# PSUM bank assignment and PE waits for the expert down-projection, its transposes and the residual add while one FFN stream runs alone

A Trainium2 kernel in raw Bass, reviewed for correctness before it was run.

## The reference

~~~python
import numpy as np
import jax
import jax.numpy as jnp
def _softmax(x, axis=-1):
    return jax.nn.softmax(x, axis=axis)
def _gelu(x):
    return jax.nn.gelu(x, approximate=True)
def _silu(x):
    return jax.nn.silu(x)
def _sigmoid(x):
    return jax.nn.sigmoid(x)
def _layernorm(x, axis=-1, eps=1e-05):
    m = jnp.mean(x, axis=axis, keepdims=True)
    v = jnp.var(x, axis=axis, keepdims=True)
    return (x - m) / jnp.sqrt(v + eps)
def _scatter_add(tgt, idx, src, axis=0):
    return tgt.at[idx].add(src)
def _segment_sum(src, seg, n):
    return jax.ops.segment_sum(src, seg, n)
kernel_name = 'mk_macaron_d1_jaxref_r8_930874'
def setup_inputs(seed: int=0):
    np.random.seed(seed)
    _w = jnp.asarray
    def _L0_attn_setup():
        import jax, jax.numpy as jnp
        import numpy as np
        DIM = 128
        HEADS = 16
        HEAD_DIM = DIM // HEADS
        ROPE_BASE = 500000.0
        SCALE = HEAD_DIM ** (-0.5)
        def _rope_cos_sin(T, dtype=jnp.float32):
            inv_freq = 1.0 / ROPE_BASE ** (jnp.arange(0, HEAD_DIM, 2, dtype=jnp.float32) / HEAD_DIM)
            t = jnp.arange(T, dtype=jnp.float32)
            freqs = t[:, None] * inv_freq[None, :]
            emb = jnp.concatenate([freqs, freqs], axis=-1)
            return (jnp.cos(emb).astype(dtype), jnp.sin(emb).astype(dtype))
        def _rotate_half(x):
            x1, x2 = jnp.split(x, 2, axis=-1)
            return jnp.concatenate([-x2, x1], axis=-1)
        def _apply_rope(x, cos, sin):
            return x * cos + _rotate_half(x) * sin
        key = jax.random.key(seed)
        k1, k2, k3 = jax.random.split(key, 3)
        B, T = (4, 512)
        x = jax.random.normal(k1, (B, T, DIM), dtype=jnp.float32)
        W_qkv = jax.random.normal(k2, (DIM, 3 * DIM), dtype=jnp.float32) * DIM ** (-0.5)
        W_out = jax.random.normal(k3, (DIM, DIM), dtype=jnp.float32) * DIM ** (-0.5)
        return {'x': x, 'W_qkv': W_qkv, 'W_out': W_out}
    _L0_attn_in = _L0_attn_setup()
    def _L0_ffn_setup():
        import jax, jax.numpy as jnp
        import numpy as np
        N_EMBD = 128
        EXPERT_SIZES = [(4, 128), (4, 256)]
        TOP_K = 2
        B, S = (1, 256)
        WIDTHS = []
        for count, size in EXPERT_SIZES:
            WIDTHS += [size] * count
        OFFSETS = np.concatenate([[0], np.cumsum(WIDTHS)]).astype(np.int64)
        E = len(WIDTHS)
        TOTAL_W = int(OFFSETS[-1])
        MAX_W = max(WIDTHS)
        def _stack_experts(w1, w2):
            W1e, W2e = ([], [])
            for e in range(E):
                off, wd = (int(OFFSETS[e]), WIDTHS[e])
                pad = MAX_W - wd
                W1e.append(jnp.pad(w1[:, off:off + wd], ((0, 0), (0, pad))))
                W2e.append(jnp.pad(w2[off:off + wd, :], ((0, pad), (0, 0))))
            return (jnp.stack(W1e), jnp.stack(W2e))
        key = jax.random.key(seed)
        k1, k2, k3, k4 = jax.random.split(key, 4)
        x = jax.random.normal(k1, (B, S, N_EMBD), jnp.float32)
        router_w = jax.random.normal(k2, (E, N_EMBD), jnp.float32) * 0.02
        w1 = jax.random.truncated_normal(k3, -3.0, 3.0, (N_EMBD, TOTAL_W), jnp.float32) * 0.02
        w2 = jax.random.truncated_normal(k4, -3.0, 3.0, (TOTAL_W, N_EMBD), jnp.float32) * 0.02
        return {'x': x, 'router_w': router_w, 'w1': w1, 'w2': w2}
    _L0_ffn_in = _L0_ffn_setup()
    _d = {'L0_attn_x': _L0_attn_in['x'], 'L0_attn_W_qkv': _L0_attn_in['W_qkv'], 'L0_attn_W_out': _L0_attn_in['W_out'], 'L0_ffn_router_w': _L0_ffn_in['router_w'], 'L0_ffn_w1': _L0_ffn_in['w1'], 'L0_ffn_w2': _L0_ffn_in['w2']}
    _x0 = _d['L0_attn_x']
    _d['L0_attn_x'] = jax.random.normal(jax.random.fold_in(jax.random.key(seed), 1), (32, 256, 128), dtype=_x0.dtype)
    del _x0
    return _d
def reference(L0_attn_x, L0_attn_W_qkv, L0_attn_W_out, L0_ffn_router_w, L0_ffn_w1, L0_ffn_w2):
    def _L0_attn_ref(x, W_qkv, W_out):
        import jax, jax.numpy as jnp
        import numpy as np
        DIM = 128
        HEADS = 16
        HEAD_DIM = DIM // HEADS
        ROPE_BASE = 500000.0
        SCALE = HEAD_DIM ** (-0.5)
        def _rope_cos_sin(T, dtype=jnp.float32):
            inv_freq = 1.0 / ROPE_BASE ** (jnp.arange(0, HEAD_DIM, 2, dtype=jnp.float32) / HEAD_DIM)
            t = jnp.arange(T, dtype=jnp.float32)
            freqs = t[:, None] * inv_freq[None, :]
            emb = jnp.concatenate([freqs, freqs], axis=-1)
            return (jnp.cos(emb).astype(dtype), jnp.sin(emb).astype(dtype))
        def _rotate_half(x):
            x1, x2 = jnp.split(x, 2, axis=-1)
            return jnp.concatenate([-x2, x1], axis=-1)
        def _apply_rope(x, cos, sin):
            return x * cos + _rotate_half(x) * sin
        B, T, D = x.shape
        H, hd = (HEADS, HEAD_DIM)
        qkv = (x @ W_qkv).reshape(B, T, 3, H, hd).transpose(2, 0, 3, 1, 4)
        q, k, v = (qkv[0], qkv[1], qkv[2])
        cos, sin = _rope_cos_sin(T, q.dtype)
        q = _apply_rope(q, cos, sin)
        k = _apply_rope(k, cos, sin)
        q_feat = jax.nn.elu(q * SCALE) + 1.0
        k_feat = jax.nn.elu(k) + 1.0
        kv = jnp.einsum('bhtd,bhtv->bhdv', k_feat, v)
        k_sum = k_feat.sum(axis=2)
        denom = jnp.maximum(jnp.einsum('bhtd,bhd->bht', q_feat, k_sum), 1e-06)
        out = jnp.einsum('bhtd,bhdv->bhtv', q_feat, kv) / denom[..., None]
        out = out.transpose(0, 2, 1, 3).reshape(B, T, D)
        return out @ W_out
    def _L0_ffn_ref(x, router_w, w1, w2):
        import jax, jax.numpy as jnp
        import numpy as np
        N_EMBD = 128
        EXPERT_SIZES = [(4, 128), (4, 256)]
        TOP_K = 2
        B, S = (1, 256)
        WIDTHS = []
        for count, size in EXPERT_SIZES:
            WIDTHS += [size] * count
        OFFSETS = np.concatenate([[0], np.cumsum(WIDTHS)]).astype(np.int64)
        E = len(WIDTHS)
        TOTAL_W = int(OFFSETS[-1])
        MAX_W = max(WIDTHS)
        def _stack_experts(w1, w2):
            W1e, W2e = ([], [])
            for e in range(E):
                off, wd = (int(OFFSETS[e]), WIDTHS[e])
                pad = MAX_W - wd
                W1e.append(jnp.pad(w1[:, off:off + wd], ((0, 0), (0, pad))))
                W2e.append(jnp.pad(w2[off:off + wd, :], ((0, pad), (0, 0))))
            return (jnp.stack(W1e), jnp.stack(W2e))
        b, s, d = x.shape
        xf = x.reshape(-1, d)
        logits = xf @ router_w.T
        probs = jax.nn.sigmoid(logits.astype(jnp.float32))
        topw, sel = jax.lax.top_k(probs, TOP_K)
        topw = topw / (topw.sum(-1, keepdims=True) + 1e-20)
        topw = topw.astype(x.dtype)
        onehot = sel[:, :, None] == jnp.arange(E)[None, None, :]
        combine = jnp.sum(topw[:, :, None] * onehot, axis=1)
        W1e, W2e = _stack_experts(w1, w2)
        h = jnp.einsum('td,edw->tew', xf, W1e)
        h = jnp.square(jax.nn.relu(h))
        y = jnp.einsum('tew,ewd->ted', h, W2e)
        out = jnp.einsum('ted,te->td', y, combine)
        return out.reshape(b, s, d)
    x = L0_attn_x
    x = x + 0.5 * _L0_ffn_ref(_layernorm(x, axis=-1), L0_ffn_router_w, L0_ffn_w1, L0_ffn_w2)
    x = x + _L0_attn_ref(_layernorm(x, axis=-1), L0_attn_W_qkv, L0_attn_W_out)
    x = x + 0.5 * _L0_ffn_ref(_layernorm(x, axis=-1), L0_ffn_router_w, L0_ffn_w1, L0_ffn_w2)
    return x
_drawn_inputs = setup_inputs
def setup_inputs(seed=0):
    import zlib
    import numpy as np
    out = dict(_drawn_inputs(seed))
    spreads = {}
    factors = {'L0_ffn_router_w': 5.616, 'L0_ffn_w1': 5.345, 'L0_ffn_w2': 4.917}
    for name, (base, spread) in spreads.items():
        noise = np.random.default_rng([zlib.crc32(name.encode()), seed]).standard_normal(out[name].shape)
        drawn = base * np.exp(spread * noise) if base else spread * noise
        out[name] = jnp.asarray(drawn.astype(out[name].dtype))
    for name, factor in factors.items():
        out[name] = (out[name] * factor).astype(out[name].dtype)
    return out
~~~

## The kernel before

This version passed the check below.

Parts that the change does not touch are left out, as marked.

~~~python
from contextlib import ExitStack
import numpy as np
import concourse.bass as bass
from concourse import mybir
F32 = mybir.dt.float32
F32R = mybir.dt.float32r
ALU = mybir.AluOpType
ACT = mybir.ActivationFunctionType
AX = mybir.AxisListType
B, T, D = 32, 256, 128
P = 128
RT = T // P
BG = 2
TG = BG * RT
NTOK = TG * P
NG = B // BG
NT = B * RT
HEADS, HD = 16, 8
HALF = HD // 2
WIDTHS = [128] * 4 + [256] * 4
EXP = len(WIDTHS)
WTOT = sum(WIDTHS)
NC = WTOT // P
CQ = NC // TG
STAGE = NC // 2
PLACES = 2 * NC
DOWN_BEHIND = 9
EXPERT = [e for e, w_ in enumerate(WIDTHS) for _ in range(w_ // P)]
TOPK = 2
PAD = 96
PIECES = [(0, 2), (2, 4), (4, 6), (6, 8)]
PIECE_FROM = [sum(WIDTHS[:e0]) // P for e0, _ in PIECES]
PIECE_TO = [sum(WIDTHS[:e1]) // P for _, e1 in PIECES]
TINY = 1.2e-38
ROOT_CUT = 2e-19
KVW = D + HEADS
ROPE_BASE = 500000.0
EPS = 1e-5
SHIFT = 5
T_FIRST, T_LAST = -3, NG + SHIFT
# ... lines 41 to 55 left out
def first(v):
    return v.c if isinstance(v, Step) else v
def last(v):
    return v.last if isinstance(v, Step) else v
def value(v):
    return v.value if isinstance(v, Step) else v
def due(v):
    assert (first(v) > 0) == (last(v) > 0)
    return first(v) > 0
def live(n):
    return first(n) >= 0 and last(n) < NG
def first_time(stream, n):
    return stream and not isinstance(n, Step) and n == 0
def done(n):
    if last(n) <= 0:
        return 0
    if first(n) >= NG:
        return NG
    assert first(n) >= 0 and last(n) <= NG
    return n
def pipeline(eng, iteration):
    for t in range(T_FIRST, T_LAST + 1):
        iteration(t, t % 2)
def constant_columns():
# ... lines 80 to 85 left out
    swapped = (np.arange(D) + D // 2) % D
    scale = np.float32(HD ** -0.5)
    tok = (RT * np.arange(P)[None, :] + np.arange(RT)[:, None]).ravel()
    head_qk = (np.arange(D) % (D // 2)) // HALF
    head_v = np.arange(D) // HD
    parts = {
        "ident": np.eye(P),
        "expert": np.broadcast_to(np.arange(EXP)[None, :], (P, EXP)),
        "cos_q": cos_k[tok].T * scale,
        "sin_q": (sin_k[tok].T * scale)[swapped],
        "cos_k": cos_k.reshape(P, RT * D),
        "sin_k": sin_k.reshape(P, RT * D),
# ... lines 98 to 105 left out
CONST, WHERE = constant_columns()
def build(nc, x_in, wqkv, wout, router, w1, w2, const, out, rows):
    ctx = ExitStack()
    with ctx:
        def sb(name, shape, dt=F32):
            return ctx.enter_context(nc.sbuf_tensor(name, shape, dt))
        def sem(name):
            return ctx.enter_context(nc.semaphore(name))
        FFN = ("f1", "f2")
        STREAMS = ("f1", "at", "f2")
# ... lines 116 to 160 left out
        cw_sum = {s: sb(f"cw_sum_{s}", [P, 1]) for s in FFN}
        yT = sb("yT", [P, NTOK])
        qb, eq = sb("qb", [P, BG, T]), sb("eq", [P, BG, T])
        qf = sb("qf", [P, NTOK])
# ... lines 165 to 184 left out
        bank = [ctx.enter_context(nc.psum_tensor(f"bank{i}", [P, 512], F32)) for i in range(8)]
        tp = bank[0]
        hp = bank[1:3]
        yp = {"f1": bank[3], "f2": bank[4]}
        a0, a1, a2 = bank[5:8]
        q_sum = a0[:].rearrange("p (b t) -> p b t", b=BG)
# ... lines 191 to 213 left out
        s_odds = per("odds", FFN)
        s_prob = per("prob", FFN)
        s_best = per("best", FFN)
        s_which = per("which", FFN)
        s_tot = per("tot", FFN)
        s_rtot = per("rtot", FFN)
        s_cw = per("cw", FFN)
        s_cwt = per("cwt", FFN)
        s_chosen = per("chosen", FFN)
        s_root = per("root", FFN)
        s_pick = per("pick", FFN)
        s_gt = per("gt", FFN)
        s_ct = per("ct", FFN)
        s_gr = per("gr", FFN)
        s_gd = per("gd", FFN)
        s_ga = {s: [sem(f"s_ga_{s}{h}") for h in range(len(PIECES))] for s in FFN}
        s_p1 = per("p1", FFN)
        s_z = per("z", FFN)
        s_sq = per("sq", FFN)
        s_hhi = per("hhi", FFN)
        s_hlo = per("hlo", FFN)
        s_p2 = per("p2", FFN)
        s_yT = per("yT", FFN)
        s_y = per("y", FFN)
        s_x = per("x", FFN)
        names = "q qa qb xq eq qf kv ka kb v xk ek kf state kvm kvs nd den rden attn at atT y x2".split()
        A = {n: sem(f"s_a_{n}") for n in names}
        other = {"f1": "f2", "f2": "f1"}
        off = {"f1": 0, "f2": SHIFT}
        def turns(s, t):
            return done(t + 1 + (1 if s == "f2" else 0) - off[other[s]])
        def alone(s, t):
            return not live(t + 1 - SHIFT) if s == "f1" else not live(t + 2)
        def chunks(t, place, behind=0):
            out = []
            for s, start in (("f1", 0), ("f2", NC)):
                for back in range(2):
                    k = place + PLACES * back - start - behind
                    step = 2 if alone(s, t - back) else 1
                    n = t - back + 1 - off[s]
                    if live(n) and k % step == 0 and 0 <= k // step < NC:
                        out.append((s, n, k // step, back))
            return out
        x_dram = x_in.rearrange("b (p r) d -> p b (r d)", r=RT)
        o_dram = out.rearrange("b (p r) d -> p b (r d)", r=RT)
        x_rows = x_sb[:].rearrange("p (b r) d -> p b (r d)", r=RT)
        block = ctx.enter_context(nc.Block())
        @block.sync
        def _(sp):
            def load(n, u):
                g, before = value(n), value((n - u) * 8)
                if due((n - u) * 8):
                    sp.wait_ge(s_load[u], before)
                    sp.sem_inc(s_gate_sp, 1)
                sp.dma_start(x_rows[:, bass.ds(g * BG, BG), :], x_dram[:, bass.ds(g * BG, BG), :]) \
                    .then_inc(s_load[u], 16)
            def load_pairs(n, trips):
                with sp.Fori(0, trips) as i:
                    for u in range(2):
                        load(Step(i, 2, n + u, trips), u)
            def broadcast(s, n):
                if not live(n):
                    return
                made, read, written = value(n + 1), value(n * 16), value(n * 16 + 16)
                used = [value(n * NC - (NC - c)) for c in PIECE_TO]
                sp.wait_ge(s_gr[s], made)
                sp.sem_inc(s_gate_sp, 1)
# ... lines 281 to 286 left out
                sp.sem_inc(s_gate_sp, 1)
                if s == "f2" and not due(n):
                    sp.wait_ge(s_w1lo, 1)
                    sp.wait_ge(s_w2lo, 1)
# ... lines 291 to 298 left out
            def store(n):
                if not live(n):
                    return
                g, final = value(n), value(n + 1)
                sp.wait_ge(s_x["f2"], final)
                sp.sem_inc(s_gate_sp, 1)
                sp.dma_start(o_dram[:, bass.ds(g * BG, BG), :], x_rows[:, bass.ds(g * BG, BG), :]) \
                    .then_inc(s_store, 16)
            def iteration(t, par):
# ... lines 308 to 311 left out
                if first_time(True, t + 1):
                    load_pairs(10, NG // 2 - 5)
                if alone("f2", t - 2):
                    store(t - 1 - SHIFT)
                if not alone("f2", t - 1):
                    store(t - SHIFT)
            first_part = WHERE["expert"][1]
# ... lines 319 to 328 left out
            pipeline(sp, iteration)
            sp.wait_ge(s_store, NG * 16)
        @block.tensor
        def _(pe):
# ... lines 333 to 355 left out
                if not live(n):
                    return
                pe.wait_ge(s_gt[s], value(n + 1))
                tp_free(t, pos)
                nc.tensor.transpose(tp[0:EXP * TG, 0:P], g_tok[s][:].rearrange("p e k -> p (e k)"), ident) \
                    .then_inc(s_ct[s], 1)
            def logits(s, n):
                if not live(n):
                    return
                pe.wait_ge(s_xT[s], value(n + 1))
                if first_time(s == "f1", n):
                    pe.wait_ge(s_router, 16)
                for k in range(TG):
                    i = mm(tp[:, k * P:k * P + PAD], xT[s][:, k * P:(k + 1) * P], router_sb[:], start=True, stop=True)
                i.then_inc(s_logit[s], 1)
            def up(s, n, c, t, par):
                u = (par + 1 + off[s]) % 2
                if c == 0:
                    pe.wait_ge(s_lo[s], value(n + 1))
                    if first_time(s == "f1", n):
                        pe.wait_ge(s_w1lo, 1)
                if c < 2:
                    m = turns(s, t) * NC
                    if due(m):
                        pe.wait_ge(s_z[other[s]], value(m))
                m = n * NC + max(c - 1, 0)
                if due(m):
                    pe.wait_ge(s_z[s], value(m))
                w = slice(c * P, (c + 1) * P)
                o = hp[c % 2][:]
                mm(o, w1_hi[:, w], x_hi[s][u][:], start=True, stop=False)
                mm(o, w1_hi[:, w], x_lo[s][u][:], start=False, stop=False)
                mm(o, w1_lo[:, w], x_hi[s][u][:], start=False, stop=True).then_inc(s_p1[s], 1)
            def down(s, n, c, t0):
                pe.wait_ge(s_hlo[s], value(n * NC + c + 1))
                if c == 0:
                    if due(n):
                        if alone(s, t0 - 1):
                            pe.wait_ge(s_yT[s], value(n))
                        else:
                            pe.wait_ge(s_x[s], value(n))
                    if s == "f2" and not due(n):
                        pe.wait_ge(s_x["f1"], SHIFT)
                    if first_time(s == "f1", n):
                        pe.wait_ge(s_w2lo, 1)
                o = yp[s][:]
                mm(o, w2_hi[:, c, :], h_hi[:, c, :], start=(c == 0), stop=False)
                mm(o, w2_hi[:, c, :], h_lo[:, c, :], start=False, stop=False)
                i = mm(o, w2_lo[:, c, :], h_hi[:, c, :], start=False, stop=(c == NC - 1))
                if c % CQ == CQ - 1:
                    i.then_inc(s_p2[s], 1)
            def back(s, n, t0):
                if not live(n):
                    return
                pe.wait_ge(s_yT[s], value(n + 1))
                o = yp[s]
                if alone(s, t0):
                    o = yp[other[s]]
                    if due(n):
                        pe.wait_ge(s_x[s], value(n))
                    if s == "f2":
                        pe.wait_ge(s_x["f1"], NG)
                for k in range(TG):
                    i = nc.tensor.transpose(o[:, k * D:(k + 1) * D], yT[:, k * P:(k + 1) * P], ident)
                i.then_inc(s_y[s], 1)
            def quarter(t, j, par):
                for place in range(CQ * j, CQ * (j + 1)):
                    for s, n, c, ago in chunks(t, place):
                        up(s, n, c, t - ago, (par + ago) % 2)
                    for s, n, c, ago in chunks(t, place, DOWN_BEHIND):
                        down(s, n, c, t - ago)
            def split_product(o, parts):
                for k, (a, b) in enumerate(parts):
                    i = mm(o, a, b, start=(k == 0), stop=(k == len(parts) - 1))
                return i
            def q(n):
                if not live(n):
                    return
                pe.wait_ge(s_lo["at"], value(n + 1))
                if first_time(True, n):
                    pe.wait_ge(s_wa_lo, 1)
                if due(n):
                    pe.wait_ge(A["attn"], value(n))
                hi, lo = x_hi["at"][0][:], x_lo["at"][0][:]
                split_product(a0[:], [(wq_hi[:], hi), (wq_hi[:], lo), (wq_lo[:], hi)]).then_inc(A["q"], 1)
            def kv(n, b):
                if not live(n):
                    return
                if b == 0:
                    if due(n):
                        pe.wait_ge(A["x2"], value(n))
                else:
                    if due(n):
                        pe.wait_ge(A["atT"], value(n))
                for r in range(RT):
                    c = slice((b * RT + r) * P, (b * RT + r + 1) * P)
                    hi, lo = x_hi["at"][0][:, c], x_lo["at"][0][:, c]
                    i = split_product((a2, a1)[b][:, r * 2 * D:(r + 1) * 2 * D],
                                      [(hi, wkv_hi[:]), (lo, wkv_hi[:]), (hi, wkv_lo[:])])
                i.then_inc(A["kv"], 1)
            def state(n):
                if not live(n):
                    return
                pe.wait_ge(A["kf"], value(n + 1))
# ... lines 460 to 476 left out
                        i = mm((a2, a0)[b][:, r * 2 * D:r * 2 * D + KVW], qf[:, k * P:(k + 1) * P],
                               kvm[:, b, :], start=True, stop=True)
                i.then_inc(A["nd"], 1)
            def attn_transpose(n):
                if not live(n):
                    return
                pe.wait_ge(A["attn"], value(n + 1))
                for k in range(TG):
                    i = nc.tensor.transpose(a1[:, k * P:(k + 1) * P], attn[:, k, :], ident)
                i.then_inc(A["at"], 1)
            def out_proj(n):
                if not live(n):
                    return
                pe.wait_ge(A["atT"], value(n + 1))
                if first_time(True, n):
                    pe.wait_ge(s_wout, 16)
                for k in range(TG):
                    i = mm(a2[:, k * D:(k + 1) * D], attnT[:, k * P:(k + 1) * P], wout_sb[:], start=True, stop=True)
                i.then_inc(A["y"], 1)
            pe.wait_ge(s_ident, 16)
            def iteration(t, par):
                transpose("f1", t + 2, t, 0)
                quarter(t, 0, par)
                state(t - 2)
                logits("f1", t + 2)
                quarter(t, 1, par)
                weight_rows("f2", t + 1 - SHIFT, t, 1)
                attend(t - 2)
                quarter(t, 2, par)
                transpose("at", t - 1, t, 2)
                quarter(t, 3, par)
                attn_transpose(t - 2)
                if alone("f1", t - 1):
                    back("f1", t, t - 1)
                if not alone("f2", t - 1):
                    back("f2", t - SHIFT, t - 1)
                transpose("f2", t + 2 - SHIFT, t, 3)
                quarter(t, 4, par)
                out_proj(t - 2)
                q(t - 1)
                logits("f2", t + 2 - SHIFT)
                quarter(t, 5, par)
                weight_rows("f1", t + 2, t, 4)
                quarter(t, 6, par)
                kv(t - 1, 0)
                kv(t - 1, 1)
                quarter(t, 7, par)
                if alone("f2", t - 1):
                    back("f2", t - SHIFT, t - 1)
                if not alone("f1", t):
                    back("f1", t + 1, t)
            pipeline(pe, iteration)
        @block.scalar
        def _(act):
            fn = nc.scalar.activation
            first_part = WHERE["expert"][1]
            act.dma_start(con[:, 0:first_part], const[:, 0:first_part]).then_inc(s_ident, 16)
            act.wait_ge(s_zero, 1)
            act.dma_start(router_sb[:, 0:EXP], router).then_inc(s_router, 16)
            def norm(s, n):
                if not live(n):
                    return
                act.wait_ge(s_nb[s], value(n + 1))
                if due(n):
                    act.wait_ge(s_t[s], value(n))
                for k in range(TG):
                    tile = x_sb[:, bass.ds(value(n * TG + k), 1), :].rearrange("p a d -> p (a d)")
                    i = fn(xn[s][:, k, :], tile, ACT.Identity, bias=nbias[s][:, k:k + 1], scale=rstd[s][:, k:k + 1])
                i.then_inc(s_xn[s], 1)
            def evacuate_x(s, n, t, pos):
                if not live(n):
                    return
                act.wait_ge(s_t[s], value(n + 1))
                for q, m in (("f1", t + 2), ("at", t - 1), ("f2", t + 2 - SHIFT)):
                    m = done(m + 1 if STREAMS.index(q) < pos else m)
                    if due(m):
                        act.wait_ge(s_lo[q], value(m))
                fn(xT[s][:], tp[:], ACT.Copy).then_inc(s_xT[s], 1)
            def exp_logits(s, n):
                if not live(n):
                    return
                act.wait_ge(s_logit[s], value(n + 1))
                if due(n):
                    act.wait_ge(s_odds[s], value(n))
                l = tp[:].rearrange("p (k e) -> p k e", k=TG)[:, :, 0:EXP]
                fn(ex[s][:], l, ACT.Exp, scale=-1.0).then_inc(s_ex[s], 1)
                if due(n):
                    act.wait_ge(s_prob[s], value(n))
                act.wait_ge(s_ex[s], value(n + 1))
                fn(odds[s][:], ex[s][:], ACT.Identity, bias=c_one[:, 0:1]).then_inc(s_odds[s], 1)
            def rows_of_weights(s, n):
                if not live(n):
                    return
                act.wait_ge(s_ct[s], value(n + 1))
                if due(n):
                    act.wait_ge(s_gd[s], value(n * 16))
                fn(g_row[s][:], tp[0:EXP * TG, 0:P], ACT.Relu, bias=c_cut[0:EXP * TG, 0:1]).then_inc(s_gr[s], 1)
            def squares(t, j):
                todo = [k for place in range(CQ * j, CQ * (j + 1)) for k in chunks(t, place)]
                for k in range(len(todo) + 1):
                    if k < len(todo):
                        s, n, c, ago = todo[k]
                        h = hid[:, c % STAGE, :]
                        act.wait_ge(s_z[s], value(n * NC + c + 1))
                        fn(h, h, ACT.Square).then_inc(s_sq[s], 1)
                    if k > 0:
                        s, n, c, ago = todo[k - 1]
                        if c % CQ == 0 or k == 1:
                            m = turns(s, t - ago) * TG + (c // CQ + 1 - TG)
                            if due(m):
                                act.wait_ge(s_p2[other[s]], value(m))
                            m = n * TG + (c // CQ + 1 - TG)
                            if due(m):
                                act.wait_ge(s_p2[s], value(m))
                        act.wait_ge(s_sq[s], value(n * NC + c + 1))
                        fn(h_hi[:, c, :], hid[:, c % STAGE, :], ACT.Copy).then_inc(s_hhi[s], 1)
            def copy_yT(s, n, t):
                if not live(n):
                    return
                act.wait_ge(s_p2[s], value(n * TG + TG))
                if due(n):
                    act.wait_ge(s_y[s], value(n))
                m = done(t - SHIFT + 1) if s == "f1" else done(t + 1)
                if due(m):
                    act.wait_ge(s_y[other[s]], value(m))
                fn(yT[:], yp[s][:], ACT.Copy, scale=0.5).then_inc(s_yT[s], 1)
            def exp_q(n):
                if live(n):
                    act.wait_ge(A["xq"], value(n + 1))
                    fn(eq[:], q_sum, ACT.Exp, bias=minus_one[:, 0:1]).then_inc(A["eq"], 1)
            def exp_k(n):
                if live(n):
                    act.wait_ge(A["xk"], value(n + 1))
                    fn(ek[:], ka[:], ACT.Exp, bias=minus_one[:, 0:1]).then_inc(A["ek"], 1)
            def copy_v(n):
                if not live(n):
                    return
                for b in range(BG):
                    act.wait_ge(A["kb"], value(n * BG + b + 1))
                    if b == 0:
                        if due(n):
                            act.wait_ge(A["state"], value(n))
                    src = (a2, a1)[b][:].rearrange("p (r c) -> p r c", r=RT)[:, :, D:2 * D]
                    fn(v_sb[:, b * RT:(b + 1) * RT, 0:D], src, ACT.Copy).then_inc(A["v"], 1)
            def copy_attnT(n):
                if live(n):
                    act.wait_ge(A["at"], value(n + 1))
                    fn(attnT, a1[:], ACT.Copy).then_inc(A["atT"], 1)
            act.wait_ge(s_pconst, 1)
            def iteration(t, par):
                n1, n2, n2_last = t + 1, t + 1 - SHIFT, t - SHIFT
                evacuate_x("f1", t + 2, t, 0)
                squares(t - 1, 7)
                norm("at", t - 1)
                exp_logits("f1", t + 2)
                squares(t, 0)
                norm("f2", t + 2 - SHIFT)
                squares(t, 1)
                rows_of_weights("f2", n2)
                if not live(t - SHIFT):
                    norm("f1", t + 3)
                if alone("f1", t - 1):
                    copy_yT("f1", t, t - 1)
                evacuate_x("at", t - 1, t, 1)
                if not alone("f2", t - 1):
                    copy_yT("f2", n2_last, t)
                squares(t, 2)
# ... lines 644 to 652 left out
                if first_time(True, t + 3):
                    act.wait_ge(s_w1, 16)
                    fn(w1_hi[:], w1_raw, ACT.Copy).then_inc(s_w1hi, 1)
                if first_time(True, t + 2):
                    act.wait_ge(s_w2, 16)
                    fn(w2_hi[:], w2_raw.rearrange("p (c d) -> p c d", c=NC), ACT.Copy).then_inc(s_w2hi, 1)
                if not alone("f1", t):
                    copy_yT("f1", n1, t)
                if alone("f2", t - 1):
                    copy_yT("f2", n2_last, t)
                squares(t, 6)
# ... lines 664 to 669 left out
        def _(pool):
# ... lines 671 to 689 left out
            def low_part(s, n, par):
                if not live(n):
                    return
                u = par if nx[s] == 2 else 0
                pool.wait_ge(s_hi[s], value(n + 1))
                gp.tensor_tensor(x_lo[s][u][:], xT[s][:], x_hi[s][u][:].bitcast(F32), ALU.subtract).then_inc(s_lo[s], 1)
# ... lines 696 to 732 left out
        def _(dve):
# ... lines 734 to 749 left out
            def stats(s, n, par):
                if not live(n):
                    return
                if s == "f1":
                    dve.wait_ge(s_load[par], value(n * 8 + (16 - 8 * par)))
                elif s == "at":
                    dve.wait_ge(s_x["f1"], value(n + 1))
                else:
                    dve.wait_ge(A["x2"], value(n + 1))
                if due(n):
# ... lines 760 to 773 left out
            def high_part(s, n, par):
                if not live(n):
                    return
                u = par if nx[s] == 2 else 0
                dve.wait_ge(s_xT[s], value(n + 1))
                v.tensor_copy(x_hi[s][u][:], xT[s][:]).then_inc(s_hi[s], 1)
# ... lines 780 to 802 left out
            def weigh_two(s, n, step):
                if not live(n):
                    return
                if step == 0:
                    dve.wait_ge(s_rtot[s], value(n + 1))
                    v.tensor_tensor(cw[s][:], best[s][:, :, 1:1 + TOPK], rtot[s][:].unsqueeze(2).to_broadcast([P, TG, TOPK]),
                                    ALU.mult).then_inc(s_cw[s], 1)
                elif step == 1:
                    dve.wait_ge(s_cw[s], value(n + 1))
                    v.tensor_scalar(cwt[s][:], cw[s][:], TINY, 0.0, ALU.max, ALU.add, accum_out=cw_sum[s][:]) \
                        .then_inc(s_cwt[s], 1)
            def choose_two(s, n):
                if not live(n):
                    return
                dve.wait_ge(s_which[s], value(n + 1))
                v.tensor_tensor(chosen[s][:], which[s][:, :, 0:TOPK].unsqueeze(3).to_broadcast([P, TG, TOPK, EXP]),
                                expert, ALU.is_equal).then_inc(s_chosen[s], 1)
            def spread_roots(s, n, step):
                if not live(n):
                    return
                if step == 0:
                    dve.wait_ge(s_root[s], value(n + 1))
                    dve.wait_ge(s_chosen[s], value(n + 1))
                    v.tensor_tensor(pick[s][:], chosen[s][:], root[s][:].unsqueeze(3).to_broadcast([P, TG, TOPK, EXP]),
                                    ALU.mult).then_inc(s_pick[s], 1)
                elif step == 1:
                    dve.wait_ge(s_pick[s], value(n + 1))
                    if due(n):
                        dve.wait_ge(s_ct[s], value(n))
                    v.tensor_reduce(g_tok[s][:].rearrange("p e k -> p k e"), pick[s][:].rearrange("p k i e -> p k e i"),
                                    AX.X, ALU.add).then_inc(s_gt[s], 1)
            def weighted(t, place):
                for s, n, c, ago in chunks(t, place):
                    if c in PIECE_FROM:
                        dve.wait_ge(s_ga[s][PIECE_FROM.index(c)], value(n * 16 + 16))
                    m = n * NC + (c - STAGE + 1)
                    if due(m):
                        dve.wait_ge(s_hlo[s], value(m))
                    m = turns(s, t - ago) * NC + (c - STAGE + 1)
                    if c < STAGE and due(m):
                        dve.wait_ge(s_hlo[other[s]], value(m))
                    dve.wait_ge(s_p1[s], value(n * NC + c + 1))
                    v.scalar_tensor_tensor(hid[:, c % STAGE, :], hp[c % 2][:], 0.0, g_all[s][:, EXPERT[c], :],
                                           ALU.max, ALU.mult).then_inc(s_z[s], 1)
            def add_moe(s, n, t0):
                if live(n):
                    y = yp[other[s] if alone(s, t0) else s]
                    dve.wait_ge(s_y[s], value(n + 1))
                    tiles = x_sb[:, bass.ds(value(n * TG), TG), :]
                    v.tensor_tensor(tiles, y[:].rearrange("p (k d) -> p k d", k=TG), tiles, ALU.add) \
                        .then_inc(s_x[s], 1)
            def rope_q_sin(n):
                if live(n):
                    if first_time(True, n):
                        dve.wait_ge(s_con, 16)
                    dve.wait_ge(A["q"], value(n + 1))
                    for here, there in ((0, P // 2), (P // 2, 0)):
                        i = v.tensor_tensor(qb[here:here + P // 2], q_sum[there:there + P // 2],
                                            sin_q[there:there + P // 2], ALU.mult)
                    i.then_inc(A["qb"], 1)
            def rope_q_cos(n):
                if live(n):
                    v.tensor_tensor(q_sum, q_sum, cos_q, ALU.mult).then_inc(A["qa"], 1)
            def rope_q_sum(n):
                if not live(n):
                    return
                dve.wait_ge(A["qa"], value(n + 1))
                dve.wait_ge(A["qb"], value(n + 1))
                v.scalar_tensor_tensor(q_sum, q_sum, 1.0, qb[:], ALU.add, ALU.add).then_inc(A["xq"], 1)
            def q_features(n):
                if live(n):
                    dve.wait_ge(A["eq"], value(n + 1))
                    if due(n):
                        dve.wait_ge(A["nd"], value(n))
                    v.scalar_tensor_tensor(qf[:].rearrange("p (b t) -> p b t", b=BG), eq[:], 1.0, q_sum, ALU.min, ALU.max) \
                        .then_inc(A["qf"], 1)
            def rope_k(n, b):
                if not live(n):
                    return
                dve.wait_ge(A["kv"], value(n * BG + b + 1))
# ... lines 883 to 906 left out
                    .then_inc(A["kvs"], 1)
            def normalise(n, step):
                if not live(n):
                    return
                if step == 0:
                    dve.wait_ge(A["nd"], value(n + 1))
                    for b in range(BG):
                        nd = (a2, a0)[b][:].rearrange("p (r c) -> p r c", r=RT)
                        i = v.tensor_scalar(den[:, b * RT:(b + 1) * RT, :], nd[:, :, D:KVW], 1e-6, None, ALU.max)
                    i.then_inc(A["den"], 1)
                elif step == 1:
                    dve.wait_ge(A["den"], value(n + 1))
                    v.reciprocal(rden[:], den[:]).then_inc(A["rden"], 1)
                elif step == 2:
                    dve.wait_ge(A["rden"], value(n + 1))
                    for b in range(BG):
                        nd = (a2, a0)[b][:].rearrange("p (r c) -> p r c", r=RT)
                        i = v.tensor_tensor(attn[:, b * RT:(b + 1) * RT, :].rearrange("p r (h c) -> p r h c", h=HEADS),
                                            nd[:, :, 0:D].rearrange("p r (h c) -> p r h c", h=HEADS),
                                            rden[:, b * RT:(b + 1) * RT, :].unsqueeze(3)
                                            .to_broadcast([P, RT, HEADS, HD]), ALU.mult)
                    i.then_inc(A["attn"], 1)
            def add_attention(n):
                if live(n):
                    dve.wait_ge(A["y"], value(n + 1))
                    tiles = x_sb[:, bass.ds(value(n * TG), TG), :]
                    v.tensor_tensor(tiles, a2[:].rearrange("p (k d) -> p k d", k=TG), tiles, ALU.add).then_inc(A["x2"], 1)
            def iteration(t, par):
                p2 = (par + SHIFT) % 2
                n1, n2, n2_last = t + 2, t + 2 - SHIFT, t + 1 - SHIFT
                if first_time(True, t + 1):
                    split_attention_weights()
                if alone("f2", t - 2):
                    add_moe("f2", t - 1 - SHIFT, t - 2)
                k_features(t - 2)
                q_features(t - 2)
                weighted(t, 0)
                high_part("f1", n1, par)
                spread_roots("f2", n2_last, 0)
                weighted(t, 1)
                spread_roots("f2", n2_last, 1)
                weighted(t, 2)
                if not alone("f1", t - 1):
                    add_moe("f1", t, t - 1)
                weighted(t, 3)
                stats("f1", t + 3, (par + 1) % 2)
                weighted(t, 4)
                take_sigmoid("f1", n1)
                mean_variance("f1", t + 3)
                if first_time(True, t + 3):
                    split_w1()
                mask_state(t - 2)
                weighted(t, 5)
                best_two("f1", n1)
                weighted(t, 6)
                where_two("f1", n1)
                weighted(t, 7)
                normalise(t - 2, 0)
                weigh_two("f1", n1, 0)
                weighted(t, 8)
                normalise(t - 2, 1)
                weigh_two("f1", n1, 1)
                weighted(t, 9)
                normalise(t - 2, 2)
                weighted(t, 10)
                high_part("at", t - 1, 0)
                choose_two("f1", n1)
                weighted(t, 11)
                weighted(t, 12)
                high_part("f2", n2, p2)
                spread_roots("f1", n1, 0)
                weighted(t, 13)
                spread_roots("f1", n1, 1)
                weighted(t, 14)
                if alone("f1", t - 1):
                    add_moe("f1", t, t - 1)
                if not alone("f2", t - 1):
                    add_moe("f2", t - SHIFT, t - 1)
                weighted(t, 15)
                rope_q_sin(t - 1)
                weighted(t, 16)
                take_sigmoid("f2", n2)
                stats("at", t, 0)
                weighted(t, 17)
                mean_variance("at", t)
                best_two("f2", n2)
                weighted(t, 18)
                add_attention(t - 2)
                where_two("f2", n2)
                weighted(t, 19)
                rope_q_cos(t - 1)
                weigh_two("f2", n2, 0)
                weighted(t, 20)
                rope_q_sum(t - 1)
                stats("f2", t + 3 - SHIFT, 0)
                weigh_two("f2", n2, 1)
                weighted(t, 21)
                mean_variance("f2", t + 3 - SHIFT)
                choose_two("f2", n2)
                rope_k(t - 1, 0)
                weighted(t, 22)
                rope_k(t - 1, 1)
                weighted(t, 23)
                rope_k_sum(t - 1)
            pipeline(dve, iteration)
_INS = ["x", "wqkv", "wout", "router", "w1", "w2", "const"]
def kernel(L0_attn_x, L0_attn_W_qkv, L0_attn_W_out, L0_ffn_router_w, L0_ffn_w1, L0_ffn_w2):
    import concourse.bacc as bacc
    from concourse.bass_utils import run_bass_kernel_spmd
    w = np.asarray(L0_attn_W_qkv).reshape(D, 3, HEADS, 2, HALF)
    qk = w[:, 0:2].transpose(0, 1, 3, 2, 4).reshape(D, 2 * D)
# ... lines 1018 to 1028 left out
    aps = [nc.dram_tensor(f"in_{n}", arrays[n].shape, F32, kind="ExternalInput").ap() for n in _INS]
    out = nc.dram_tensor("out_x", (B, T, D), F32, kind="ExternalOutput").ap()
    rows = {s: nc.dram_tensor(f"rows_{s}", (EXP, NTOK), F32).ap() for s in ("f1", "f2")}
# ... lines 1032 to 1035 left out
~~~

## The change

While only one FFN stream is active, the other stream does not use its output bank. The change alternates whole groups between the two banks by parity: `y_bank(s, n)` names one bank for the down products, the copy to `yT`, the transposes back and the residual add of a group. Consecutive lonely groups then sit in different banks, so `down` only has to wait for the add of two groups earlier. New waits cover the hand-over between lonely and shared operation, and `back` loses its own bank waits.

~~~diff
--- before.py
+++ after.py
@@ -243,8 +243,12 @@
         def turns(s, t):
             return done(t + 1 + (1 if s == "f2" else 0) - off[other[s]])
         def alone(s, t):
             return not live(t + 1 - SHIFT) if s == "f1" else not live(t + 2)
+        def lonely(s, n):
+            return n < SHIFT if s == "f1" else n >= NG - 1 - SHIFT
+        def y_bank(s, n):
+            return yp[other[s] if lonely(s, n) and n % 2 else s]
         def chunks(t, place, behind=0):
             out = []
             for s, start in (("f1", 0), ("f2", NC)):
                 for back in range(2):
@@ -385,46 +389,42 @@
                 o = hp[c % 2][:]
                 mm(o, w1_hi[:, w], x_hi[s][u][:], start=True, stop=False)
                 mm(o, w1_hi[:, w], x_lo[s][u][:], start=False, stop=False)
                 mm(o, w1_lo[:, w], x_hi[s][u][:], start=False, stop=True).then_inc(s_p1[s], 1)
-            def down(s, n, c, t0):
+            def down(s, n, c):
                 pe.wait_ge(s_hlo[s], value(n * NC + c + 1))
                 if c == 0:
-                    if due(n):
-                        if alone(s, t0 - 1):
-                            pe.wait_ge(s_yT[s], value(n))
-                        else:
-                            pe.wait_ge(s_x[s], value(n))
-                    if s == "f2" and not due(n):
-                        pe.wait_ge(s_x["f1"], SHIFT)
+                    if lonely(s, n) and lonely(s, n - 2):
+                        if n >= 2:
+                            pe.wait_ge(s_x[s], n - 1)
+                    elif s == "f2" and lonely(s, n) and n % 2:
+                        pe.wait_ge(s_x["f1"], NG)
+                    elif due(n):
+                        pe.wait_ge(s_x[s], n)
+                    if s == "f2" and n == 0:
+                        pe.wait_ge(s_x["f1"], SHIFT // 2 * 2)
                     if first_time(s == "f1", n):
                         pe.wait_ge(s_w2lo, 1)
-                o = yp[s][:]
+                o = y_bank(s, n)[:]
                 mm(o, w2_hi[:, c, :], h_hi[:, c, :], start=(c == 0), stop=False)
                 mm(o, w2_hi[:, c, :], h_lo[:, c, :], start=False, stop=False)
                 i = mm(o, w2_lo[:, c, :], h_hi[:, c, :], start=False, stop=(c == NC - 1))
                 if c % CQ == CQ - 1:
                     i.then_inc(s_p2[s], 1)
-            def back(s, n, t0):
+            def back(s, n):
                 if not live(n):
                     return
                 pe.wait_ge(s_yT[s], value(n + 1))
-                o = yp[s]
-                if alone(s, t0):
-                    o = yp[other[s]]
-                    if due(n):
-                        pe.wait_ge(s_x[s], value(n))
-                    if s == "f2":
-                        pe.wait_ge(s_x["f1"], NG)
+                o = y_bank(s, n)
                 for k in range(TG):
                     i = nc.tensor.transpose(o[:, k * D:(k + 1) * D], yT[:, k * P:(k + 1) * P], ident)
                 i.then_inc(s_y[s], 1)
             def quarter(t, j, par):
                 for place in range(CQ * j, CQ * (j + 1)):
                     for s, n, c, ago in chunks(t, place):
                         up(s, n, c, t - ago, (par + ago) % 2)
                     for s, n, c, ago in chunks(t, place, DOWN_BEHIND):
-                        down(s, n, c, t - ago)
+                        down(s, n, c)
             def split_product(o, parts):
                 for k, (a, b) in enumerate(parts):
                     i = mm(o, a, b, start=(k == 0), stop=(k == len(parts) - 1))
                 return i
@@ -506,11 +506,11 @@
                 transpose("at", t - 1, t, 2)
                 quarter(t, 3, par)
                 attn_transpose(t - 2)
                 if alone("f1", t - 1):
-                    back("f1", t, t - 1)
+                    back("f1", t)
                 if not alone("f2", t - 1):
-                    back("f2", t - SHIFT, t - 1)
+                    back("f2", t - SHIFT)
                 transpose("f2", t + 2 - SHIFT, t, 3)
                 quarter(t, 4, par)
                 out_proj(t - 2)
                 q(t - 1)
@@ -521,11 +521,11 @@
                 kv(t - 1, 0)
                 kv(t - 1, 1)
                 quarter(t, 7, par)
                 if alone("f2", t - 1):
-                    back("f2", t - SHIFT, t - 1)
+                    back("f2", t - SHIFT)
                 if not alone("f1", t):
-                    back("f1", t + 1, t)
+                    back("f1", t + 1)
             pipeline(pe, iteration)
         @block.scalar
         def _(act):
             fn = nc.scalar.activation
@@ -598,9 +598,9 @@
                     act.wait_ge(s_y[s], value(n))
                 m = done(t - SHIFT + 1) if s == "f1" else done(t + 1)
                 if due(m):
                     act.wait_ge(s_y[other[s]], value(m))
-                fn(yT[:], yp[s][:], ACT.Copy, scale=0.5).then_inc(s_yT[s], 1)
+                fn(yT[:], y_bank(s, n)[:], ACT.Copy, scale=0.5).then_inc(s_yT[s], 1)
             def exp_q(n):
                 if live(n):
                     act.wait_ge(A["xq"], value(n + 1))
                     fn(eq[:], q_sum, ACT.Exp, bias=minus_one[:, 0:1]).then_inc(A["eq"], 1)
@@ -843,11 +843,11 @@
                         dve.wait_ge(s_hlo[other[s]], value(m))
                     dve.wait_ge(s_p1[s], value(n * NC + c + 1))
                     v.scalar_tensor_tensor(hid[:, c % STAGE, :], hp[c % 2][:], 0.0, g_all[s][:, EXPERT[c], :],
                                            ALU.max, ALU.mult).then_inc(s_z[s], 1)
-            def add_moe(s, n, t0):
+            def add_moe(s, n):
                 if live(n):
-                    y = yp[other[s] if alone(s, t0) else s]
+                    y = y_bank(s, n)
                     dve.wait_ge(s_y[s], value(n + 1))
                     tiles = x_sb[:, bass.ds(value(n * TG), TG), :]
                     v.tensor_tensor(tiles, y[:].rearrange("p (k d) -> p k d", k=TG), tiles, ALU.add) \
                         .then_inc(s_x[s], 1)
@@ -936,9 +936,9 @@
                 n1, n2, n2_last = t + 2, t + 2 - SHIFT, t + 1 - SHIFT
                 if first_time(True, t + 1):
                     split_attention_weights()
                 if alone("f2", t - 2):
-                    add_moe("f2", t - 1 - SHIFT, t - 2)
+                    add_moe("f2", t - 1 - SHIFT)
                 k_features(t - 2)
                 q_features(t - 2)
                 weighted(t, 0)
                 high_part("f1", n1, par)
@@ -946,9 +946,9 @@
                 weighted(t, 1)
                 spread_roots("f2", n2_last, 1)
                 weighted(t, 2)
                 if not alone("f1", t - 1):
-                    add_moe("f1", t, t - 1)
+                    add_moe("f1", t)
                 weighted(t, 3)
                 stats("f1", t + 3, (par + 1) % 2)
                 weighted(t, 4)
                 take_sigmoid("f1", n1)
@@ -978,11 +978,11 @@
                 weighted(t, 13)
                 spread_roots("f1", n1, 1)
                 weighted(t, 14)
                 if alone("f1", t - 1):
-                    add_moe("f1", t, t - 1)
+                    add_moe("f1", t)
                 if not alone("f2", t - 1):
-                    add_moe("f2", t - SHIFT, t - 1)
+                    add_moe("f2", t - SHIFT)
                 weighted(t, 15)
                 rope_q_sin(t - 1)
                 weighted(t, 16)
                 take_sigmoid("f2", n2)
~~~

## The check

The check is the build for the chip, then a run in the instruction-level simulator with its race detector on. The run must end, and the outputs must be finite and agree with the reference within bounds. The ways it can end:

A. it passes
B. a data race: two accesses to the same memory (SBUF, PSUM or DRAM) that nothing orders, a PSUM bank conflict among them
C. a semaphore race: a wait that different increments can meet, or an increment or clear that is not ordered with a wait and can change what the wait sees
D. deadlock or hang: instructions wait on each other for ever, whether the build finds the cycle, the simulator stops, or the run times out
E. NaN or inf turns up in an output or on the way
F. wrong values: finite, but they differ from the reference by more than the check allows
G. a read of memory that was never written or still holds another tile's data, or an access out of bounds
H. the build refuses the kernel: no space, an operand or instruction that the hardware rules do not allow, or a check of the builder such as low-precision accumulation
I. the chip stops the program with an error

## The review, before the run

Constants: NG=16, NC=12, CQ=3, PLACES=24, DOWN_BEHIND=9, SHIFT=5. Group n of f1 starts in iteration t=n-1, and group n of f2 in t=n+4. `alone("f1", n-1)` is n<5 and `alone("f2", n+4)` is n>=10, so `lonely` agrees with the old predicate.

**Banks and readers.** `down`, `copy_yT`, `back` and `add_moe` all call `y_bank(s, n)`, so each group stays in one bank. Within a group the order is s_p2, s_yT, s_y, s_x. The next writer of a bank needs only the s_x of its last user.

**f1, n=0..4.** Banks are 3,4,3,4,3. n=2,3,4 wait for s_x ≥ 1,2,3, which are the adds of n=0,1,2. Those adds run on DVE in iteration n-2 after `weighted(t, 14)`, before PE reaches place 9 of iteration n-1. Safe.

**f2, n=0** takes bank 4, last used by f1's n=3. It waits for `SHIFT // 2 * 2` = 4 adds. Correct.

**f2 tail.** n=10 stays in bank 4 and waits for s_x ≥ 10. n=11 takes bank 3 after `s_x["f1"]` ≥ 16. n=12..15 wait for s_x ≥ 11..14. The first down of f2 is at place 21. For n=10, `back("f2", 9)` comes after quarter 3 of the same iteration, hence earlier. For n ≥ 12, the add of n-2 opens the DVE iteration. Safe.

**f1, n=4 to n=5: least trust.** Group 4 is lonely and even, so it uses bank 3. Group 5 is not lonely and also uses bank 3. `down("f1", 5, 0)` skips the first two branches and reaches `elif due(n): pe.wait_ge(s_x[s], n)`, which is s_x["f1"] ≥ 5, the add of group 4.

- Position of the wait: t=4, place 9. `chunks(4, 9, 9)` gives k=0. `alone("f1", 4)` is `not live(0)`, which is false, so step=1, n=5 and c=0. Place 9 lies in `quarter(t, 3, par)`.
- Position of the work it needs: at t=4, `alone("f1", t - 1)` is `not live(-1)`, which is true. So `back("f1", 4)` is issued in iteration 4, after `attn_transpose(t - 2)`, which follows quarter 3. The other call, `back("f1", t + 1)` under `not alone("f1", t)`, is skipped at t=3, so nothing issues it earlier.
- Counts: `back` has run for n=0..3, so s_y["f1"]=4. `add_moe("f1", 4)` waits for s_y ≥ 5, so s_x["f1"] stops at 4.

PE therefore waits for an add that needs transposes queued behind the wait in PE's own in-order stream. DVE closes a second cycle. `add_moe("f1", 4)` stands after `weighted(4, 14)`, and the up products of places 10 to 14 are also behind PE's stalled wait.

The old code escaped this. For n=5 its test `alone(s, t0 - 1)` was true, so it waited only for s_yT ≥ 5, and group 4's transposes went to the other bank. With both groups in bank 3, weakening the wait to s_yT would let `back` overwrite group 5's partial sums. Either the bank of group 4 or the place of its `back` has to change.

**Before that point.** Down products of n+1 and transposes of n go to different banks, so start flags do not clear each other's written bits. `yT` is guarded by s_y in `copy_yT`. PE against ACT or DVE on one bank is ordered by s_p2, s_yT, s_y and s_x. No earlier race shows up.

**Semaphores.** s_x is raised only by DVE, in group order, so no wait is ambiguous. s_p2 still gets four increments per group.

**Builder, shapes, numerics.** Both banks are [128, 512] fp32 and the arithmetic is unchanged. `pipeline` passes integers, so `n % 2` and the comparisons are valid. No new operand forms appear.

Chances: A 4%, B 2%, C 1%, D 90%, E 0.5%, F 1.5%, G 0.5%, H 0.4%, I 0.1%.

Forecast: D.

## The result

The version deadlocked.

~~~text
DeadlockException: Deadlock detected!
simulate(): machine quiescent with 56 timeline(s) still parked — deadlock:
  core 0 I-10773: parked on SemWait { wait: SyncWait { sync_type: semaphore, id: 194, ant_name: Some("s_p1_f1"), wait_mode: sem_ge_imm, wait_value: Some(71), wait_reg: None }, receive_overhead_ns: 7 }
  core 0 I-10775: parked on DeviceAcquire { device: Engine { engine: DVE, component: WAIT_STAGE }, role: OTHER, parts: DeviceParts { mask: 65535, mode: 0 } }
  core 0 I-10777: parked on DeviceAcquire { device: Engine { engine: DVE, component: WAIT_STAGE }, role: OTHER, parts: DeviceParts { mask: 65535, mode: 0 } }
  core 0 I-10779: parked on DeviceAcquire { device: Engine { engine: DVE, component: WAIT_STAGE }, role: OTHER, parts: DeviceParts { mask: 65535, mode: 0 } }
  core 0 I-1812: parked on DeviceAcquire { device: Engine { engine: PE, component: WAIT_STAGE }, role: OTHER, parts: DeviceParts { mask: 65535, mode: 0 } }
  core 0 I-1812: parked on SemWait { wait: SyncWait { sync_type: semaphore, id: 210, ant_name: Some("s_x_f1"), wait_mode: sem_ge_imm, wait_value: Some(5), wait_reg: None }, receive_overhead_ns: 29 }
  core 0 I-1813: parked on DeviceAcquire { device: Engine { engine: PE, component: WAIT_STAGE }, role: OTHER, parts: DeviceParts { mask: 65535, mode: 0 } }
  core 0 I-1814: parked on DeviceAcquire { device: Engine { engine: PE, component: WAIT_STAGE }, role: OTHER, parts: DeviceParts { mask: 65535, mode: 0 } }
  core 0 I-1816: parked on DeviceAcquire { device: Engine { engine: PE, component: WAIT_STAGE }, role: OTHER, parts: DeviceParts { mask: 65535, mode: 0 } }
  core 0 I-1817: parked on DeviceAcquire { device: Engine { engine: PE, component: WAIT_STAGE }, role: OTHER, parts: DeviceParts { mask: 65535, mode: 0 } }
  core 0 I-1818: parked on DeviceAcquire { device: Engine { engine: PE, component: WAIT_STAGE }, role: OTHER, parts: DeviceParts { mask: 65535, mode: 0 } }
  core 0 I-1820: parked on DeviceAcquire { device: Engine { engine: PE, component: WAIT_STAGE }, role: OTHER, parts: DeviceParts { mask: 65535, mode: 0 } }
  core 0 I-1821: parked on DeviceAcquire { device: Engine { engine: PE, component: WAIT_STAGE }, role: OTHER, parts: DeviceParts { mask: 65535, mode: 0 } }
  core 0 I-1828: parked on DeviceAcquire { device: Engine { engine: PE, component: WAIT_STAGE }, role: OTHER, parts: DeviceParts { mask: 6553
~~~

## The repair

A later version passed the same check. Against the failing version:

~~~diff
--- before.py
+++ after.py
@@ -240,20 +240,22 @@
         A = {n: sem(f"s_a_{n}") for n in names}
         other = {"f1": "f2", "f2": "f1"}
         off = {"f1": 0, "f2": SHIFT}
         def turns(s, t):
             return done(t + 1 + (1 if s == "f2" else 0) - off[other[s]])
         def alone(s, t):
             return not live(t + 1 - SHIFT) if s == "f1" else not live(t + 2)
         def lonely(s, n):
             return n < SHIFT if s == "f1" else n >= NG - 1 - SHIFT
+        def aside(s, n):
+            return lonely(s, n) and ((SHIFT - n) % 2 == 1 if s == "f1" else (NG - SHIFT - n) % 2 == 0)
         def y_bank(s, n):
-            return yp[other[s] if lonely(s, n) and n % 2 else s]
+            return yp[other[s] if aside(s, n) else s]
         def chunks(t, place, behind=0):
             out = []
             for s, start in (("f1", 0), ("f2", NC)):
                 for back in range(2):
                     k = place + PLACES * back - start - behind
                     step = 2 if alone(s, t - back) else 1
                     n = t - back + 1 - off[s]
                     if live(n) and k % step == 0 and 0 <= k // step < NC:
                         out.append((s, n, k // step, back))
@@ -387,27 +389,27 @@
                     pe.wait_ge(s_z[s], value(m))
                 w = slice(c * P, (c + 1) * P)
                 o = hp[c % 2][:]
                 mm(o, w1_hi[:, w], x_hi[s][u][:], start=True, stop=False)
                 mm(o, w1_hi[:, w], x_lo[s][u][:], start=False, stop=False)
                 mm(o, w1_lo[:, w], x_hi[s][u][:], start=False, stop=True).then_inc(s_p1[s], 1)
             def down(s, n, c):
                 pe.wait_ge(s_hlo[s], value(n * NC + c + 1))
                 if c == 0:
-                    if lonely(s, n) and lonely(s, n - 2):
-                        if n >= 2:
-                            pe.wait_ge(s_x[s], n - 1)
-                    elif s == "f2" and lonely(s, n) and n % 2:
+                    two_banks = n <= SHIFT if s == "f1" else n > NG - SHIFT
+                    if two_banks and n >= 2:
+                        pe.wait_ge(s_x[s], n - 1)
+                    elif s == "f2" and aside(s, n):
                         pe.wait_ge(s_x["f1"], NG)
-                    elif due(n):
+                    elif not two_banks and n >= 1:
                         pe.wait_ge(s_x[s], n)
                     if s == "f2" and n == 0:
-                        pe.wait_ge(s_x["f1"], SHIFT // 2 * 2)
+                        pe.wait_ge(s_x["f1"], SHIFT)
                     if first_time(s == "f1", n):
                         pe.wait_ge(s_w2lo, 1)
                 o = y_bank(s, n)[:]
                 mm(o, w2_hi[:, c, :], h_hi[:, c, :], start=(c == 0), stop=False)
                 mm(o, w2_hi[:, c, :], h_lo[:, c, :], start=False, stop=False)
                 i = mm(o, w2_lo[:, c, :], h_hi[:, c, :], start=False, stop=(c == NC - 1))
                 if c % CQ == CQ - 1:
                     i.then_inc(s_p2[s], 1)
             def back(s, n):
~~~

## Which parts matter

Each of these was run through the same check:

- only the part of the repair at lines 249 to 250 (from `def y_bank(s, n):`) of the failing version: deadlocked, as before

## Why

**Numbers.** NC is 12, CQ is 3 and SHIFT is 5. Group n of f1 starts its up products in iteration t = n-1. `lonely("f1", n)` holds for n = 0 to 4, so group 4 is the last lonely one and group 5 the first shared one. The failing `y_bank` gave group 4 the home bank because 4 is even, and group 5 always has the home bank. Groups 4 and 5 therefore shared one bank at the hand-over, and `down("f1", 5, 0)` fell through to:

`elif due(n): pe.wait_ge(s_x[s], n)`

That is a wait for `s_x["f1"]` ≥ 5, which only the add of group 4 can satisfy.

**Code order on PE, iteration 4.** `alone("f1", 4)` is false, so f1 runs one chunk per place. `down(5, 0)` is issued at place 9, inside `quarter(t, 3, par)`, just after the up product of chunk 9. Below that quarter stand `attn_transpose(t - 2)` and then, since `alone("f1", 3)` is true, `back("f1", t)` for group 4. The up product of chunk 10 belongs to place 10, also below the wait.

**Code order on DVE, iteration 4.** `weighted(t, 10)` comes first. `add_moe("f1", t)` for group 4 comes only after `weighted(t, 14)`.

**The cycle.** PE stands at the wait for five adds. The fifth add needs `s_y["f1"]` ≥ 5, from transposes further down PE's own stream. DVE cannot reach the add either, because `weighted` at place 10 needs the up product that PE has not issued.

The tool shows both ends. PE is parked on `s_x_f1` with value 5. DVE is parked on `s_p1_f1` with value 71, and 5·12 + 10 + 1 = 71 is group 5, chunk 10. Among the PE waits shown, only `down("f1", 5, 0)` asks for `s_x["f1"]` ≥ 5.

**The repair needs two parts together.**

- `aside` counts parity back from the hand-over: f1 groups 0, 2 and 4 take the other bank, 1 and 3 the home bank. Group 5 then shares its bank with group 3 instead of group 4.
- `two_banks = n <= SHIFT if s == "f1"` brings group 5 into the two-groups-back rule, so it waits for `s_x["f1"]` ≥ 4. The fourth add belongs to group 3 and sits in iteration 3.

The partial run decides that the first is not enough. With only `aside` and `y_bank` changed it deadlocked as before, since the wait for 5 adds was still there.

The second part alone was not run. By the code it would be wrong: the first down product of group 5 would overwrite home-bank sums of group 4 with no wait in the code shown that orders it after `copy_yT`. So this is a cure and not a silenced check: the wait drops because the bank's last user really is group 3.

`pe.wait_ge(s_x["f1"], SHIFT)` for f2's group 0 does not break the cycle, but it follows from the new map. Group 4 of f1 now sits in f2's bank, so five adds must be done there. For f2 from group 1 on, the rewritten conditions give the same banks and waits as before: 11, 13 and 15 aside, and the `n - 1` wait from 12.

**Not settled.** The final values of `s_y` and `s_x` are not printed. The lower wait without the bank move, and the repair without the `SHIFT` line, were not run.

## On a chip

A chip would be expected to hang here too: the cycle lies in the program order of PE and DVE and in semaphores that nothing else in the code shown raises. The Trainium skill's page "Debugging Trainium Hangs" lists an unsatisfiable set of semaphore waits as a cause of hangs, and its page "TensorE: Matmul & The Clock Gate" says matmuls stay in program order, so PE cannot run the later transposes first. No chip run is shown.

## The review in hindsight

The review was right in letter and cause. The deciding step was to test the parity rule at the boundary between lonely and shared groups: "Group 4 is lonely and even, so it uses bank 3. Group 5 is not lonely and also uses bank 3." It then placed the wait (place 9, quarter 3) against `back("f1", 4)`, which follows quarter 3 in the same iteration. Its remark that the up products of places 10 to 14 are stuck behind the wait is what the tool shows as `s_p1_f1` at 71.

One sentence is loose: "Either the bank of group 4 or the place of its `back` has to change." Read as a remedy it is too weak. The partial run moved group 4's bank and still deadlocked, because `elif due(n): pe.wait_ge(s_x[s], n)` still asked for the fifth add. Moving `back` alone would leave `add_moe("f1", 4)` after `weighted(4, 14)` on DVE, behind up products that PE has not issued (not run). The review had the DVE order written down and did not carry it into that sentence.

## What to carry to other kernels

When buffers alternate by parity for only part of a run, list the buffer of the last group inside the regime and the first group outside it; if the two are the same, check that the wait for the earlier group's last read can be met where it stands. Here counting parity back from the boundary made f1's two differ, while f2's groups 9 and 10 share a bank in the passing version too. For each wait moved or added on an in-order engine, find the instruction that raises the semaphore to the waited value and follow its needs back; if any of them stands later in the waiting engine's own stream, the kernel hangs. Change the buffer map and the waits derived from it together: here the new map with the old wait still deadlocked.
